# A change to a kernel

A Trainium2 kernel in raw Bass. Each change is traced through the code before it is run; then its result is given, and at the end why.

## The inputs

The reference program's inputs, by name, type and shape:

~~~text
L0_attn_hidden_states: float32 [4, 256, 512]
L0_attn_Wqkv: float32 [512, 544]
L0_attn_Wo: float32 [512, 512]
L0_ffn_router_w: float32 [512, 16]
L0_ffn_router_b: float32 [16]
L0_ffn_router_bias: float32 [16]
L0_ffn_ew1: float32 [16, 512, 128]
L0_ffn_eb1: float32 [16, 128]
L0_ffn_ew2: float32 [16, 512, 128]
L0_ffn_eb2: float32 [16, 128]
L0_ffn_ew3: float32 [16, 128, 512]
L0_ffn_eb3: float32 [16, 512]
L0_ffn_sw1: float32 [512, 256]
L0_ffn_sb1: float32 [256]
L0_ffn_sw2: float32 [512, 256]
L0_ffn_sb2: float32 [256]
L0_ffn_sw3: float32 [256, 512]
L0_ffn_sb3: float32 [512]
~~~

## The kernel

This version passes the check below. Parts that the changes do not touch are left out, as marked.

~~~python
from contextlib import ExitStack
import numpy as np
import concourse.bass as bass
from concourse import mybir
from concourse.alu_op_type import AluOpType as ALU
F32 = mybir.dt.float32
BF16 = mybir.dt.bfloat16
I32 = mybir.dt.int32
U32 = mybir.dt.uint32
ACT = mybir.ActivationFunctionType
AX_X = mybir.AxisListType.X
ds = bass.ds
P = 128
BATCH, SEQ, DIM = 4, 256, 512
TOKENS = BATCH * SEQ
NT = TOKENS // P
KC = DIM // P
# ... lines 18 to 27 left out
LAST = LEAD
# ... lines 29 to 32 left out
HEADS, HD = 32, 16
QT = SEQ // P
# ... lines 35 to 42 left out
R_MAX = R_REST + 6 + QT * STEPS
ROWS = R_MAX + 3
# ... lines 45 to 47 left out
C_ID, C_IOTA, C_PIDX, C_ROW, C_PART, C_END = 0, 128, 256, 257, 273, 275
# ... lines 49 to 58 left out
def shape_constants():
# ... lines 60 to 81 left out
    at = np.arange(SEQ)
# ... lines 83 to 89 left out
def build(nc, x_in, wqkv_in, wo_in, rw_in, rb_in, rbias_in, ew1, eb1, ew2, eb2, ew3, eb3,
          sw1, sb1, sw2, sb2, sw3, sb3, const_f, const_b, rows_q, rows_k, out):
    with ExitStack() as ctx:
        def sb(name, shape, dt=F32):
            return ctx.enter_context(nc.sbuf_tensor(name, shape, dt))
        sems = {}
        def sem(name):
            if name not in sems:
                sems[name] = ctx.enter_context(nc.semaphore(name))
            return sems[name]
# ... lines 100 to 130 left out
        ident = cf[:, C_ID:C_ID + P]
# ... lines 132 to 139 left out
        def view(kind, shape, dt=F32, at=None):
            n = int(np.prod(shape[1:]))
            words = n if dt != BF16 else (n + 1) // 2
            if at is None:
                at = used[kind]
# ... lines 145 to 206 left out
        qside = view("att", [P, 2, HEADS, SEQ], BF16)
        kT = view("att", [P, BATCH, SEQ], BF16)
        kp_at = used["att"]
        kp = view("att", [HD, 3, SEQ], BF16)
        odd = view("att", [P, SEQ])
        m3 = view("att", [P, HEADS, 3])
        nm = view("att", [P, QT, HEADS])
        mr = view("att", [QT * HEADS, P])
        mp = view("att", [QT * HEADS, 3, P], BF16)
        vv = view("att", [P, BATCH, QT, 2 * HD + 2])
        sums = (view("att", [P, SEQ], at=kp_at), view("att", [P, SEQ], at=used["att"]))
        kvT = view("att", [2 * HD, SEQ])
        used["att"] = max(used["att"], early)
        aT = [view("att", [P, KC, SEQ]) for _ in range(2)]
        xa = [a.rearrange("p c t -> p (c t)").rearrange("p (t d) -> p t d", t=QT) for a in aT[::-1]]
        xaT0 = view("att", [P, KC, SEQ])
        rest_of = xaT0[:, 0]
        inverse = xaT0[:, 1:3].rearrange("p c t -> p (c t)")[:, 0:3 * SEQ // 2].bitcast(BF16).rearrange("p (k t) -> p k t", k=3)
        pr_at = used["att"]
        pr = view("att", [P, 2, 2, 3 * 2 * P])
        xaT = (xaT0, view("att", [P, KC, SEQ], at=pr_at))
        rb = view("att", [P, 2, SEQ], at=pr_at + KC * SEQ)
# ... lines 229 to 234 stand in the diff
        ps_rank = ps[:, PS_MISC, 256:384].rearrange("p (t e) -> p t e", e=E)
# ... lines 236 to 241 stand in the diff
            return ap.to_broadcast(shape)
        e3f = xgT[0:GROWS, 0].rearrange("p c q -> p (c q)")
        e3t = xgT[0:GROWS, 1].rearrange("p c q -> p (c q)")
        block = ctx.enter_context(nc.Block())
        LN = ((range(0, NT // 2), range(NT // 2, NT)), tuple(range(QT * b, QT * (b + 1)) for b in range(BATCH)))
        ITEMS = (0, 1, None, 2, 3)
        K_RUNS = ((0, 3), (3, 2), (5, 1))
        FIRST_COUNTS = ((1, 2),) * 8 + ((2, 2),) * 2
        def first_heads(b, n):
            i = len(ITEMS) * (b - 2) + n
            at = sum(c for counts in FIRST_COUNTS[:i] for c in counts)
            half = at + FIRST_COUNTS[i][0]
# ... lines 254 to 261 stand in the diff
        def experts_in(eng, e, part):
            w = (ew1, ew2)[part]
            eng.dma_start(w12[:, e:e + EG, :, part * INTER:(part + 1) * INTER].rearrange("p e c f -> p (e c) f"),
                          w[e:e + EG].rearrange("e (c p) f -> p (e c) f", p=P)).then_inc(sem(f"ew_in{e // EG}"), 16)
        def k_rows(eng, b):
            eng.dma_start(kT[0:R_REST, b], k_dram[b].rearrange("d r t -> (d r) t")).then_inc(sem(f"q_in{b % 2}0"), 16)
# ... lines 268 to 302 left out
        def att_sp():
            sp = nc.sync
            def outs(b, items=range(len(ITEMS))):
                for n in items:
                    c = ITEMS[n]
                    sp.wait_ge(sem("parts"), len(ITEMS) * b + n + 1)
                    if c is None:
                        for at, count in K_RUNS:
                            sp.dma_start(k_dram[b, :, at:at + count], kp[:, 0:count]).then_inc(sem("k_out"), 16)
                    else:
                        sp.dma_start(q_dram[b, :, c * P:(c + 1) * P, :].rearrange("k p t -> p k t"), qp[:, :, c, :]).then_inc(sem(f"q_out{c}"), 16)
            def q_rows(b, first, last):
                p = b % 2
# ... lines 316 to 322 stand in the diff
                                 ).then_inc(sem(f"q_in{p}{0 if first == 0 else 1}"), 16)
                if first == 0:
                    sp.wait_ge(sem("k_out"), 16 * len(K_RUNS) * (b + 1))
                    k_rows(sp, b)
            def m_rows(b, half):
                p = b % 2
                heads = slice(half * HEADS // 2, (half + 1) * HEADS // 2)
                rows = [slice(q * HEADS + heads.start, q * HEADS + heads.stop) for q in range(QT)]
                sp.wait_ge(sem("m_parts"), 2 * b + half + 1)
                for q in range(QT):
                    sp.dma_start(m_dram[p, :, rows[q], :].rearrange("k r q -> r k q"), mp[rows[q]]).then_inc(sem("m_out"), 16)
                sp.wait_ge(sem("m_out"), 32 * (2 * b + half + 1))
                for q in range(QT):
                    sp.dma_start(qside[R_MAX:ROWS, p, heads, q * P:(q + 1) * P], m_dram[p, :, rows[q], :]).then_inc(sem(f"m_in{half}"), 16)
            outs(0, (0, 1, 2, 3))
            sp.wait_ge(sem("comb"), NT // 2)
            q_rows(0, 0, HEADS // 2)
# ... lines 340 to 343 left out
            sp.wait_ge(sem("comb"), NT)
# ... lines 345 to 349 left out
            def sums_of_even(p):
                b, c = p // KC, p % KC
                last = b + 1 == BATCH
                sp.wait_ge(sem("oT"), 2 * p + 1)
                if last and c == 1:
                    sp.wait_ge(sem("inverse"), b)
                if last and c >= 2:
                    sp.wait_ge(sem("normed"), 2 * b + c - 1)
                into, rows = (sums[(c + 1) % 2], slice(0, P, 2)) if last else (sums[b % 2], slice(2 * c, P, 32) if c else slice(0, P, 2))
                sp.dma_start(into[rows], aT[b % 2][rows.start + 1::rows.step, c]).then_inc(sem(f"even_sums{p % 2}"), 16)
            def odd_in(p):
                b, c = p // KC, p % KC
                last = b + 1 == BATCH
                sp.wait_ge(sem("oT"), 2 * p + 2)
                into, rows = (sums[(c + 1) % 2], slice(0, P, 2)) if last else (sums[b % 2], slice(2 * c, P, 32) if c else slice(0, P, 2))
                sp.dma_start(into[rows.start + 1::rows.step], odd[rows]).then_inc(sem(f"odd_in{p % 2}"), 16)
                sp.wait_ge(sem(f"even_sums{p % 2}"), 16 * (p // 2 + 1))
                sp.dma_start(aT[b % 2][1::2, c], odd[1::2]).then_inc(sem(f"odd_in{p % 2}"), 16)
# ... lines 368 to 385 left out
        def _(sp):
            for n in range(0, NT, 2):
                sp.dma_start(x[:, n:n + 2, :], x_in[n * P:(n + 2) * P, :].rearrange("(t p) d -> p t d", p=P)).then_inc(sem(f"x_in{n // 2}"), 16)
# ... lines 389 to 412 left out
            def link(ins):
                done[0] += 1
                ins.then_inc(sem("e3"), 1)
                pool.wait_ge(sem("e3"), done[0])
# ... lines 417 to 424 left out
            def link(ins):
                done[0] += 1
                ins.then_inc(sem("gparts"), 1)
                pool.wait_ge(sem("gparts"), done[0])
# ... lines 429 to 437 left out
        def ln_rstd(f, n):
            nc.gpsimd.wait_ge(sem("var"), 2 * f + n + 1)
            at = slice(LN[f][n][0], LN[f][n][-1] + 1)
            nc.gpsimd.tensor_tensor(rstd[:, at], varE[:, at], neghalf[:, at], ALU.pow).then_inc(sem("rstd"), 1)
        def ffn_pool(f):
# ... lines 443 to 474 left out
            last = [pool.to_reg(2 * rest + k + 1) for k in range(LAST)]
            for k, done in enumerate(last):
                pool.wait_ge(sem("rowl"), f + 1)
                pool.wait_ge(sem(f"y_sb{f}"), done)
                par = k % 2
# ... lines 480 to 486 left out
        def att_pool():
            pool = nc.gpsimd
            def parts(b, n):
# ... lines 490 to 494 left out
                pool.tensor_tensor(low[:, 2, :], r, low[:, 1, :], ALU.subtract).then_inc(sem("parts"), 1)
# ... lines 496 to 498 left out
            pool.dma_start(qside[R_REST:R_MAX, 0], rows_q).then_inc(sem("rows_in"), 16)
            pool.dma_start(kT[R_REST:ROWS], rows_k).then_inc(sem("rows_in"), 16)
# ... lines 501 to 507 left out
            parts(1, 2)
            pool.wait_ge(sem("comb"), NT)
# ... lines 510 to 528 stand in the diff
        @block.gpsimd
        def _(pool):
# ... lines 531 to 539 left out
        def xn_bank(f, t):
            return (PS_XT if f == 0 else PS_S) + t % 2
        def xnT_copy(f, t):
# ... lines 543 to 545 left out
            nc.scalar.copy(xnT[:, t].rearrange("p c q -> p (c q)"), ps[:, xn_bank(f, t), :]).then_inc(sem("xnT"), 1)
        def ffn_act(f):
# ... lines 548 to 561 left out
            act.copy(lgT[:], ps[:, PS_XT, 0:2 * P]).then_inc(sem("lgT"), 1)
            act.wait_ge(sem("lg"), f + 1)
            act.activation(t16[:].rearrange("p t e -> p (t e)"), lg[:].rearrange("p t e -> p (t e)"), ACT.Exp).then_inc(sem("rexp"), 1)
            def shared(first, last):
                for t in range(first, last):
                    if t == 4 + f:
                        for n in range(2):
                            act.wait_ge(sem("gt"), 2 * f + n + 1)
                            act.copy(gateT[:, 4 * n:4 * n + 4, :].rearrange("e t q -> e (t q)"), ps[0:GROWS, PS_XT + n, :]).then_inc(sem("gateT"), 1)
# ... lines 571 to 586 left out
            def gather_copy(j, par):
                act.wait_ge(sem(f"xgt{f}"), j + 1)
                act.copy(xgT[:, par].rearrange("p c q -> p (c q)"), ps[:, PS_XT + par, :]).then_inc(sem(f"xgT{f}"), 1)
            def silu(j, par):
                act.wait_ge(sem(f"gu{f}"), j + 1)
                act.activation(sg[:, par, 0:INTER], ps[:, PS_GU + par, 0:P], ACT.Silu, bias=ebj[:, 0, ds(j, 1)]).then_inc(sem(f"silu{f}"), 1)
            def weights_copy(j, par, e):
                if not (type(j) is int and j < 2):
                    act.wait_ge(sem(f"gu{f}"), j - 1)
                act.copy(wj[:, par].rearrange("p c f -> p (c f)"), w12[:, ds(e, 1)].rearrange("p a c f -> p (a c f)")).then_inc(sem(f"wj{f}"), 1)
# ... lines 597 to 599 left out
            act.copy(ebj[:].rearrange("p n j -> p (n j)"), ps[:, PS_HT, 0:2 * JP]).then_inc(sem("ebj"), 1)
# ... lines 601 to 624 left out
        def att_act():
# ... lines 626 to 634 left out
            def item(b, n):
                c = ITEMS[n]
                if c is None:
# ... lines 638 to 641 left out
                    act.mul(kp[:, 0, :], ps[0:HD, PS_A, 0:SEQ], HD ** -0.5)
                    act.copy(kvT[:], ps[0:2 * HD, PS_A, 0:SEQ]).then_inc(sem("kvT"), 1)
                else:
# ... lines 645 to 647 left out
                    act.copy(qp[:, 0, c, :], ps[:, PS_ST + c, 0:SEQ]).then_inc(sem("q1"), 1)
            def outputs(n):
                p = n // 2
                b, c = p // KC, p % KC
# ... lines 652 to 664 stand in the diff
                    act.wait_ge(sem("parts"), len(ITEMS) * BATCH)
                if n == 1:
                    for c in range(KC):
# ... lines 668 to 682 stand in the diff
            act.activation(mark[:, 0:1], neghalf[:, 0:1], ACT.Exp)
# ... lines 684 to 690 stand in the diff
            outputs(8 * BATCH - 1)
            for t in range(1, 4):
                xnT_copy(1, t)
            xnT_copy(1, 4)
            xnT_copy(1, 5)
        @block.scalar
        def _(act):
            act.dma_start(cf[:], const_f).then_inc(sem("cf_in"), 16)
            act.wait_ge(sem("pool_set"), 2)
            act.copy(mark[:, 0:1], neghalf[:, 0:1])
# ... lines 701 to 715 left out
        def ln_stats(f, n):
# ... lines 717 to 726 left out
            at = slice(tiles[0], tiles[-1] + 1)
            dve.tensor_scalar(varE[:, at], mv[:, at, 1], EPS, None, ALU.add).then_inc(sem("var"), 1)
        def ln_rows(f, t):
            dve = nc.vector
            dve.wait_ge(sem("rstd"), 2 * f + 1 + [t in tiles for tiles in LN[f]].index(True))
            dve.tensor_scalar(xn[:, t, :], x[:, t, :], mv[:, t, 0:1], rstd[:, t:t + 1],
                              ALU.subtract, ALU.mult).then_inc(sem("xn"), 1)
        def ffn_dve(f):
# ... lines 735 to 737 left out
            def link(ins):
                count[0] += 1
                ins.then_inc(chain, 1)
                dve.wait_ge(chain, count[0])
# ... lines 742 to 780 left out
            def scores():
                dve.wait_ge(sem("rexp"), f + 1)
                link(dve.tensor_reduce(red[:], t16[:], AX_X, ALU.add))
                link(dve.reciprocal(red[:], red[:]))
                link(dve.tensor_tensor(t16[:], t16[:], bc(red[:, :, None], [P, NT, E]), ALU.mult))
                link(dve.tensor_tensor(sc[:], t16[:], bc(rbc[:, 1:2, :], [P, NT, E]), ALU.add))
# ... lines 787 to 978 left out
        def att_norm(b):
# ... lines 980 to 983 left out
            for q in range(QT):
                t = QT * b + q
                dve.tensor_scalar(xa[b % 2][:, q, :], x[:, t, :], mv[:, t, 0:1], rstd[:, t:t + 1],
                                  ALU.subtract, ALU.mult).then_inc(sem("a_xn"), 1)
        def att_dve(pairs_x, shared_h, shared_x):
            dve = nc.vector
            link = link_a
            def rest(b, n):
# ... lines 992 to 994 left out
                if c is None:
                    dve.wait_ge(sem("kvT"), b + 1)
                    dve.scalar_tensor_tensor(out=rb[0:HD, i % 2], in0=kvT[0:HD, :], scalar=HD ** -0.5, in1=kp[:, 0, :],
                                             op0=ALU.mult, op1=ALU.subtract).then_inc(sem("rest"), 1)
                else:
                    dve.wait_ge(sem("q1"), KC * b + c + 1)
                    dve.tensor_tensor(rb[:, i % 2], ps[:, PS_ST + c, 0:SEQ], qp[:, 0, c, :], ALU.subtract).then_inc(sem("rest"), 1)
# ... lines 1002 to 1027 stand in the diff
                    dve.wait_ge(sem(f"odd_in{par}"), 64 * (b + 1))
                link(dve.reciprocal(sums[b % 2], sums[b % 2]))
                split(b)
            def invert_half(b, half):
                if half == 0:
                    for par in range(2):
# ... lines 1034 to 1046 stand in the diff
                link(dve.tensor_copy(inverse[:, 1], rest_of))
                dve.tensor_tensor(inverse[:, 2], rest_of, inverse[:, 1], ALU.subtract).then_inc(sem("inverse"), 1)
            def normalise(b, half):
                dve.wait_ge(sem("inverted"), 2 * b + half + 1)
                two = aT[b % 2][:, 2 * half:2 * half + 2].rearrange("p c t -> p (c t)")
                dve.tensor_tensor(two, ps[:, PS_A, :], two, ALU.mult).then_inc(sem("normed"), 1)
            def normalise_last(c):
# ... lines 1054 to 1056 left out
                s = sums[(c + 1) % 2]
                dve.reciprocal(s, s).then_inc(sem("a_rec"), 1)
                dve.wait_ge(sem("a_rec"), c + 1)
                dve.tensor_tensor(aT[b % 2][:, c, :], aT[b % 2][:, c, :], s, ALU.mult).then_inc(sem("normed"), 1)
            def residual(b, t):
                dve.wait_ge(sem("a_wo"), QT * b + t + 1)
                at = QT * b + t
                dve.tensor_tensor(x[:, at, :], ps[:, at_bank(b, t), :], x[:, at, :], ALU.add).then_inc(sem("att_x"), 1)
            def row_stats(t):
                dve.wait_ge(sem("att_x"), t + 1)
# ... lines 1067 to 1097 left out
            values(1)
            att_norm(3)
            rest(1, 4)
# ... lines 1101 to 1114 stand in the diff
                        maxima_signed(0, 0)
            for b in range(BATCH):
                more = b + 1 < BATCH
                for q in range(HEADS // 4):
                    n = 8 * b + q
                    if q == 0:
                        maxima_signed(b, 1)
# ... lines 1122 to 1136 stand in the diff
                        normalise(b - 1, 1)
                    if q in (5, 7) and not more:
# ... lines 1139 to 1171 stand in the diff
                        row_stats(QT * (b - 1) + 1)
                        ln_stats(1, b - 1)
            normalise_last(KC - 2)
# ... lines 1175 to 1177 left out
            for t in range(QT):
                residual(BATCH - 1, t)
# ... lines 1180 to 1193 left out
        def shared_up(f, t, parts=(0, 1)):
            pe = nc.tensor
            pair, half = t // 2, t % 2
# ... lines 1197 to 1205 left out
        def ffn_pe(f):
# ... lines 1207 to 1321 left out
            def down(j, par, e, before=None):
# ... lines 1323 to 1325 left out
                pe.matmul(ps[:, PS_Y + par, :], hj[:, par, :], w3[:, ds(e, 1), :], start=True, stop=True).then_inc(sem(f"y{f}"), 1)
# ... lines 1327 to 1361 left out
        def att_pe(shared_down):
# ... lines 1363 to 1371 left out
            def q_product(b, c, chunks=range(KC)):
# ... lines 1373 to 1378 left out
                for k in chunks:
                    ins = pe.matmul(ps[:, PS_ST + c, 0:SEQ], wq[:, k, c * P:(c + 1) * P], xaT[b % 2][:, k, :], start=(k == 0), stop=(k == KC - 1))
                if KC - 1 in chunks:
                    ins.then_inc(sem("a_q"), 1)
            def kv_product(b, chunks=range(KC)):
                if 0 in chunks and b >= 1:
                    pe.wait_ge(sem("v_in"), b)
                for k in chunks:
                    ins = pe.matmul(ps[0:2 * HD, PS_A, 0:SEQ], wkv[:, k, :], xaT[b % 2][:, k, :], start=(k == 0), stop=(k == KC - 1))
                if KC - 1 in chunks:
                    ins.then_inc(sem("a_k"), 1)
            def v_turn(b):
                pe.wait_ge(sem("kvT"), b + 1)
# ... lines 1392 to 1440 stand in the diff
                    for k in range(3):
                        ins = pe.matmul(ps[:, PS_A, c % 2 * SEQ:(c % 2 + 1) * SEQ], cb[:, B_SEL + c * P:B_SEL + (c + 1) * P], inverse[:, k],
                                        start=(k == 0), stop=(k == 2))
                ins.then_inc(sem("inverted"), 1)
# ... lines 1445 to 1450 stand in the diff
                for h in heads:
# ... lines 1452 to 1458 stand in the diff
            pe.wait_ge(sem("wqkv_in"), 32)
            for b in range(BATCH):
                for n, c in enumerate(ITEMS):
# ... lines 1462 to 1464 left out
                    else:
                        early_heads, late_heads = first_heads(b, n)
# ... lines 1467 to 1469 left out
                        first_scores(late_heads)
                    if (b, n) == (3, 1):
                        max_turn(0, 0)
# ... lines 1473 to 1482 left out
            for b in range(BATCH):
                more = b + 1 < BATCH
                for q in range(HEADS // 4):
                    n = 8 * b + q
                    if (b, q) == (0, 0):
# ... lines 1488 to 1500 stand in the diff
                        inverse_rows(b - 1, q - 4)
# ... lines 1502 to 1533 stand in the diff
                            pe.wait_ge(sem("s_max"), HEADS * BATCH)
                        if q in (5, 6):
# ... lines 1536 to 1542 stand in the diff
            xn_turn(1, 0)
            weigh(last)
            for t in range(1, 4):
                xn_turn(1, t)
            pe.wait_ge(sem("oT"), last + 1)
            out_part(BATCH - 1, 0, 1)
            for c in range(KC - 2):
                out_part(BATCH - 1, 1, c)
            for t in range(QT):
                out_part(BATCH - 1, t, KC - 2)
            xn_turn(1, 4)
# ... lines 1554 to 1560 stand in the diff
        def _(pe):
            pe.wait_ge(sem("cf_in"), 16)
# ... lines 1563 to 1585 left out
~~~

## The check

Each version is built for the chip and then run in the instruction-level simulator with its race detector on. The run must end, and the outputs must be finite and agree with the reference within bounds. A version can fail by a data race, a semaphore race, a deadlock, NaN or inf, wrong values, a read of memory that it has not written, or a refusal by the build. The simulator fills memory that was never written with NaN and refuses most reads of bytes that still belong to an earlier tile. The race detector takes semaphore waits and drains, with what follows from them, as order. Queue order serves between TensorE's matmuls and transposes, except in the row-tile case below; on another engine it does not order a compute instruction's write after an earlier compute instruction's read, whatever the distance. It also counts as data races, when nothing orders them, two engines on one PSUM bank and 32-partition quadrant, reads included; two matmuls from different row tiles of one tiling mode into one bank and quadrant; and two Pool instructions in which different Q7 cores both read or both write the same 16 partitions, the cores being counted from each operand's start partition. A wait on an engine's compute instruction covers its earlier compute instructions. Most reads of SBUF or PSUM bytes last written under another tensor's name are refused, padding included.

## Change 1, to the kernel above

~~~diff
--- before.py
+++ after.py
@@ -229,6 +229,8 @@
         qp = view("att", [P, 3, KC, SEQ], BF16, at=pr_at + 2 * 3 * 2 * P)
         def pr_blocks(par, pair):
             return pr[:, par, pair, :].rearrange("p (n h q) -> p n h q", n=3, h=2)
+        def pr_pairs(par):
+            return pr[:, par].rearrange("p a (n h q) -> p a n h q", n=3, h=2)
         ps = ctx.enter_context(nc.psum_tensor("ps", [P, 8, 512], F32))
         PS_GU, PS_HT, PS_Y, PS_XT, PS_MISC = 0, 2, 3, 5, 7
         ps_logit = ps[:, PS_MISC, 0:256].rearrange("p (c j e) -> p j c e", c=2, j=NT // 2)[:, :, :, 0:E]
@@ -236,6 +238,11 @@
         ps_count = ps[:, PS_MISC, 384:384 + E]
         ps_list = ps[:, PS_MISC, 416:416 + 2 * JP]
         PS_ST, PS_S, PS_O, PS_A = 0, 4, 6, 7
+        UNITS = 3
+        S_BANKS = range(3, 6)
+        ps_o = ps[:, PS_O, 0:SEQ]
+        def ps_max(n):
+            return ps[0:QT * HEADS, PS_O if n else PS_S, 0:P]
         def z_bank(t):
             return PS_HT if t == 7 else PS_Y + t % 2
         def bc(ap, shape):
@@ -254,8 +261,8 @@
             return range(at, half), range(half, half + FIRST_COUNTS[i][1])
         def xa_bank(b, t):
             return PS_S + t if b < 2 else PS_S
-        def m_bank(b, half):
-            return PS_S if (b, half) == (0, 0) else PS_A
+        def s_bank(b, h):
+            return PS_S + 1 + h % 2 if b == 0 else S_BANKS[(HEADS * (b - 1) + h) % len(S_BANKS)]
         def at_bank(b, t):
             return PS_S + 1 - t if b + 2 == BATCH else PS_O if b + 1 == BATCH and t == 1 else PS_A
         Q_INS = (16 * (len(QPART) + 1), 16 * len(QPART))
@@ -316,7 +323,7 @@
                 for c in range(first // 8, last // 8):
                     sp.wait_ge(sem(f"q_out{c}"), 16 * (b + 1))
                 if b >= 2:
-                    sp.wait_ge(sem("st_done"), HEADS // 2 * (b - 2) + last // 2)
+                    sp.wait_ge(sem("st_done"), UNITS * (8 * (b - 2) + last // 4))
                 for r in range(len(QPART)):
                     sp.dma_start(qside[r:R_REST:SPREAD, p, first:last],
                                  q_dram[b, QPART[r], first * HD:last * HD].rearrange("(h d) t -> d h t", d=HD)
@@ -510,19 +517,52 @@
             for n in range(3, len(ITEMS)):
                 parts(1, n)
             pool.dma_start(qside[R_REST:R_MAX, 1], rows_q).then_inc(sem("rows1_in"), 16)
+            def maxima_parts(b, half):
+                n = 2 * b + half
+                pool.wait_ge(sem("m_read"), n + 1)
+                pool.tensor_tensor(mr[:], mr[:], mp[:, 0, :], ALU.subtract).then_inc(sem("m_chain"), 1)
+                pool.wait_ge(sem("m_chain"), 2 * n + 1)
+                pool.tensor_copy(mp[:, 1, :], mr[:]).then_inc(sem("m_chain"), 1)
+                pool.wait_ge(sem("m_chain"), 2 * n + 2)
+                pool.tensor_tensor(mp[:, 2, :], mr[:], mp[:, 1, :], ALU.subtract).then_inc(sem("m_parts"), 1)
+            def inverse_parts(b):
+                pool.wait_ge(sem("inverted_sums"), b + 1)
+                if b >= 1:
+                    pool.wait_ge(sem("inverted"), 2 * b)
+                pool.tensor_copy(inverse[:, 0], sums[b % 2]).then_inc(sem("split"), 1)
+                pool.wait_ge(sem("split"), 3 * b + 1)
+                pool.tensor_tensor(rest_of, sums[b % 2], inverse[:, 0], ALU.subtract).then_inc(sem("split"), 1)
+                pool.wait_ge(sem("split"), 3 * b + 2)
+                pool.tensor_copy(inverse[:, 1], rest_of).then_inc(sem("split"), 1)
+                pool.wait_ge(sem("split"), 3 * b + 3)
+                pool.tensor_tensor(inverse[:, 2], rest_of, inverse[:, 1], ALU.subtract).then_inc(sem("inverse"), 1)
             for b in (2, 3):
                 for n in range(len(ITEMS)):
+                    if (b, n) == (3, 2):
+                        maxima_parts(0, 0)
                     parts(b, n)
-            def later_zero(n):
-                for pair in range(2):
-                    pool.wait_ge(sem("exp"), 2 * n + pair + 1)
-                    diagonal = pr_blocks(n % 2, pair)[:, 0:3:2]
-                    pool.affine_select(diagonal, diagonal, [[0, 2], [0, 2], [1, P]], ALU.is_ge, 0.0,
-                                       base=0, channel_multiplier=-1).then_inc(sem("sel"), 1)
+            def later_zero(n, unit):
+                pool.wait_ge(sem("exp"), UNITS * n + unit + 1)
+                if unit < 2:
+                    diagonal = pr_blocks(n % 2, unit)[:, 0]
+                    shape = [[0, 2], [1, P]]
+                else:
+                    diagonal = pr_pairs(n % 2)[:, :, 2]
+                    shape = [[0, 2], [0, 2], [1, P]]
+                pool.affine_select(diagonal, diagonal, shape, ALU.is_ge, 0.0,
+                                   base=0, channel_multiplier=-1).then_inc(sem("sel"), 1)
             for b in range(BATCH):
                 for q in range(HEADS // 4):
-                    later_zero(8 * b + q)
-                    if q == 3 and b >= 2:
+                    later_zero(8 * b + q, 0)
+                    later_zero(8 * b + q, 1)
+                    if q == 0:
+                        maxima_parts(b, 1)
+                    if q == 4 and b + 1 < BATCH:
+                        maxima_parts(b + 1, 0)
+                    later_zero(8 * b + q, 2)
+                    if q == 2 and b >= 1 and b + 1 < BATCH:
+                        inverse_parts(b - 1)
+                    if q == 4 and b >= 2:
                         ln_rstd(1, b - 2)
             ln_rstd(1, 2)
             ln_rstd(1, 3)
@@ -652,13 +692,23 @@
                 act.wait_ge(sem("pv"), n + 1)
                 if n % 2 == 0:
                     if b >= 2 and c == 0:
+                        act.wait_ge(sem("a_low"), b - 1)
+                    if b >= 2 and c == 2:
                         act.wait_ge(sem("a_wo"), QT * (b - 1))
-                    act.copy(aT[b % 2][:, c, :], ps[:, PS_O, 0:SEQ]).then_inc(sem("oT"), 1)
+                    act.copy(aT[b % 2][:, c, :], ps_o).then_inc(sem("oT"), 1)
                 else:
                     if p >= 1:
                         act.wait_ge(sem(f"odd_in{(p - 1) % 2}"), 32 * ((p - 1) // 2 + 1))
-                    act.copy(odd[:], ps[:, PS_O, 0:SEQ]).then_inc(sem("oT"), 1)
-            def exps(n):
+                    act.copy(odd[:], ps_o).then_inc(sem("oT"), 1)
+            def maxima_out(b, half):
+                n = 2 * b + half
+                act.wait_ge(sem("m_t"), n + 1)
+                if n >= 1:
+                    act.wait_ge(sem("m_parts"), n)
+                    act.wait_ge(sem("m_out"), 32 * n)
+                act.copy(mp[:, 0, :], ps_max(n))
+                act.copy(mr[:], ps_max(n)).then_inc(sem("m_read"), 1)
+            def exps_ready(n):
                 if n == 0:
                     act.wait_ge(sem("a_q"), KC * BATCH)
                     act.wait_ge(sem("a_k"), BATCH)
@@ -668,15 +718,19 @@
                         act.wait_ge(sem(f"q_out{c}"), 16 * BATCH)
                 if n >= 2:
                     act.wait_ge(sem("pv"), n - 1)
-                for pair in range(2):
-                    act.wait_ge(sem("st_done"), 2 * n + pair + 1)
-                    bank = PS_ST + 2 * pair
-                    act.activation(pr[:, n % 2, pair, :], ps[:, bank:bank + 2, :].rearrange("p a b -> p (a b)")[:, 0:768], ACT.Exp).then_inc(sem("exp"), 1)
+            def exp_unit(n, unit):
+                act.wait_ge(sem("st_done"), UNITS * n + unit + 1)
+                if unit < 2:
+                    act.activation(pr[:, n % 2, unit, 0:2 * SEQ], ps[:, PS_ST + unit, :], ACT.Exp).then_inc(sem("exp"), 1)
+                else:
+                    act.activation(pr[:, n % 2, :, 2 * SEQ:], ps[:, PS_ST + unit, :].rearrange("p (a q) -> p a q", a=2), ACT.Exp).then_inc(sem("exp"), 1)
             xa_copy(0, (0, 1))
             for b in range(BATCH):
                 for n in range(len(ITEMS)):
                     if n == 4 and b + 1 < BATCH:
                         xa_copy(b + 1, (0,) if b == 2 else (0, 1))
+                    if (b, n) == (3, 2):
+                        maxima_out(0, 0)
                     item(b, n)
                 if b == 2:
                     xa_copy(b + 1, (1,))
@@ -684,7 +738,14 @@
             for b in range(BATCH):
                 for q in range(HEADS // 4):
                     n = 8 * b + q
-                    exps(n)
+                    exps_ready(n)
+                    exp_unit(n, 0)
+                    exp_unit(n, 1)
+                    if q == 0:
+                        maxima_out(b, 1)
+                    if q == 4 and b + 1 < BATCH:
+                        maxima_out(b + 1, 0)
+                    exp_unit(n, 2)
                     if n >= 1:
                         outputs(n - 1)
             xnT_copy(1, 0)
@@ -1002,26 +1063,18 @@
             def values(b):
                 dve.wait_ge(sem("a_v"), b + 1)
                 dve.tensor_copy(vv[:, b, :, 1:2 * HD:2], ps[:, PS_A, SEQ:SEQ + QT * 2 * HD].rearrange("p (t d) -> p t d", t=QT)[:, :, HD:]).then_inc(sem("v_in"), 1)
-            def maxima(b, h, bank):
+            def maxima(b, h):
                 dve.wait_ge(sem("s_done"), HEADS * b + h + 1)
-                dve.tensor_reduce(m3[:, h:h + 1, :], ps[:, bank, 0:3 * P].rearrange("p (n k) -> p n k", n=3),
+                dve.tensor_reduce(m3[:, h:h + 1, :], ps[:, s_bank(b, h), 0:3 * P].rearrange("p (n k) -> p n k", n=3),
                                   AX_X, ALU.max).then_inc(sem("s_max"), 1)
             def maxima_signed(b, half):
                 hs = slice(half * HEADS // 2, (half + 1) * HEADS // 2)
                 dve.wait_ge(sem("s_max"), HEADS * b + hs.stop)
+                if 2 * b + half >= 1:
+                    dve.wait_ge(sem("m_t"), 2 * b + half)
                 link(dve.tensor_tensor(m3[:, hs, 1], m3[:, hs, 1], m3[:, hs, 2], ALU.max))
                 dve.tensor_scalar(nm[:, 0, hs], m3[:, hs, 0], -1.0, None, ALU.mult)
                 dve.tensor_scalar(nm[:, 1, hs], m3[:, hs, 1], -1.0, None, ALU.mult).then_inc(sem("m_nm"), 1)
-            def maxima_parts(b, half):
-                n = 2 * b + half
-                dve.wait_ge(sem("m_t"), n + 1)
-                if n >= 1:
-                    dve.wait_ge(sem("m_out"), 32 * n)
-                src = ps[0:QT * HEADS, m_bank(b, half), 0:P]
-                link(dve.tensor_copy(mp[:, 0, :], src))
-                link(dve.tensor_tensor(mr[:], src, mp[:, 0, :], ALU.subtract))
-                link(dve.tensor_copy(mp[:, 1, :], mr[:]))
-                dve.tensor_tensor(mp[:, 2, :], mr[:], mp[:, 1, :], ALU.subtract).then_inc(sem("m_parts"), 1)
             def invert(b):
                 for par in range(2):
                     dve.wait_ge(sem(f"even_sums{par}"), 32 * (b + 1))
@@ -1034,13 +1087,9 @@
                         dve.wait_ge(sem(f"even_sums{par}"), 32 * (b + 1))
                         dve.wait_ge(sem(f"odd_in{par}"), 64 * (b + 1))
                 at = sums[b % 2][:, half * P:(half + 1) * P]
-                link(dve.reciprocal(at, at))
-            def split_high(b):
-                link(dve.tensor_copy(inverse[:, 0], sums[b % 2]))
-                link(dve.tensor_tensor(rest_of, sums[b % 2], inverse[:, 0], ALU.subtract))
-            def split_low():
-                link(dve.tensor_copy(inverse[:, 1], rest_of))
-                dve.tensor_tensor(inverse[:, 2], rest_of, inverse[:, 1], ALU.subtract).then_inc(sem("inverse"), 1)
+                ins = dve.reciprocal(at, at)
+                if half == 1:
+                    ins.then_inc(sem("inverted_sums"), 1)
             def split(b):
                 link(dve.tensor_copy(inverse[:, 0], sums[b % 2]))
                 link(dve.tensor_tensor(rest_of, sums[b % 2], inverse[:, 0], ALU.subtract))
@@ -1101,14 +1150,12 @@
             for b in (2, 3):
                 for n in range(len(ITEMS)):
                     early_heads, late_heads = first_heads(b, n)
-                    if (b, n) == (3, 2):
-                        maxima_parts(0, 0)
                     for h in early_heads:
-                        maxima(0, h, PS_S + 1 + h % 2)
-                    maxima(0, late_heads[0], PS_S + 1 + late_heads[0] % 2)
+                        maxima(0, h)
+                    maxima(0, late_heads[0])
                     rest(b, n)
                     for h in late_heads[1:]:
-                        maxima(0, h, PS_S + 1 + h % 2)
+                        maxima(0, h)
                     if n == 3:
                         values(b)
                     if (b, n) == (3, 0):
@@ -1122,15 +1169,15 @@
                     if q == 4 and more:
                         maxima_signed(b + 1, 0)
                     if more:
-                        maxima(b + 1, 4 * q, PS_S)
-                        maxima(b + 1, 4 * q + 1, PS_S + 1)
+                        maxima(b + 1, 4 * q)
+                        maxima(b + 1, 4 * q + 1)
+                    if q == 2 and b >= 2:
+                        residual(b - 2, 1)
                     if q == 2 and b >= 1:
                         if more:
                             invert_half(b - 1, 0)
                         else:
                             invert(b - 1)
-                    if q == 3 and b >= 1 and more:
-                        split_high(b - 1)
                     if q == 7 and b >= 1 and more:
                         residual(b - 1, 0)
                     if q == 4 and not more:
@@ -1139,33 +1186,25 @@
                         normalise_last(q // 2 - 2)
                     if q == 6 and not more:
                         residual(b - 1, 0)
-                    if q == 0 and b >= 2:
-                        residual(b - 2, 1)
                     if more:
-                        maxima(b + 1, 4 * q + 2, PS_S)
-                        maxima(b + 1, 4 * q + 3, PS_S + 1)
-                    if q == 0:
-                        maxima_parts(b, 1)
+                        maxima(b + 1, 4 * q + 2)
+                        maxima(b + 1, 4 * q + 3)
                     if q == 2 and b >= 1 and more:
                         invert_half(b - 1, 1)
-                    if q == 3 and b >= 1 and more:
-                        split_low()
                     if q == 3 and not more:
                         normalise(b - 1, 0)
                     if q == 4 and b >= 1 and more:
                         normalise(b - 1, 0)
                     if q == 5 and b >= 1 and more:
                         normalise(b - 1, 1)
-                    if q == 4 and more:
-                        maxima_parts(b + 1, 0)
                     if q == 7 and b >= 1:
                         row_stats(QT * (b - 1))
-                    if q == 1 and b >= 2:
+                    if q == 3 and b >= 2:
                         row_stats(QT * (b - 2) + 1)
                         ln_stats(1, b - 2)
                     if b + 1 == BATCH and q in (3, 4, 5, 6):
                         if q == 3:
-                            dve.wait_ge(sem("st_done"), HEADS // 2 * b)
+                            dve.wait_ge(sem("st_done"), UNITS * 8 * b)
                         ln_rows(1, q - 3)
                     if b + 1 == BATCH and q == 7:
                         residual(b - 1, 1)
@@ -1392,49 +1431,59 @@
                 for q in range(QT):
                     ins = pe.transpose(ps[:, PS_A, SEQ + q * 2 * HD:SEQ + (q + 1) * 2 * HD], kvT[:, q * P:(q + 1) * P], cf[0:2 * HD, C_ID:C_ID + 2 * HD])
                 ins.then_inc(sem("a_v"), 1)
-            def scores(b, h, bank):
+            def scores(b, h):
                 p = b % 2
-                n = HEADS * b + h
-                if n >= 2:
-                    pe.wait_ge(sem("s_max"), HEADS if b == 1 and h < 2 else n - 1)
+                if b == 0 and h >= 2:
+                    pe.wait_ge(sem("s_max"), h - 1)
+                if b >= 1:
+                    pe.wait_ge(sem("s_max"), max(HEADS, HEADS * b + h - len(S_BANKS) + 1))
                 if h % (HEADS // 2) == 0:
                     half = h // (HEADS // 2)
                     if (b, half) != (1, 1):
                         pe.wait_ge(sem(f"q_in{p}{half}"), Q_INS[half] * (b // 2 + 1 if half == 0 or p == 0 else 1))
-                o = ps[:, bank, :]
+                o = ps[:, s_bank(b, h), :]
                 pe.matmul(o.rearrange("p (n k) -> p n k", k=P)[:, 0:3:2, :], identb, mask, start=True, stop=True)
                 pe.matmul(o[:, 0:P], qside[0:R_MAX, p, h, 0:P], kT[0:R_MAX, b, 0:P], start=False, stop=True, skip_group_check=True)
                 pe.matmul(o[:, P:3 * P], qside[0:R_MAX, p, h, P:2 * P], kT[0:R_MAX, b, :], start=False, stop=True,
                           skip_group_check=True).then_inc(sem("s_done"), 1)
-            def scores_t(b, g):
-                n = 16 * b + g
-                if n >= 2:
-                    pe.wait_ge(sem("exp"), n - 1)
-                if g % 8 == 0:
-                    pe.wait_ge(sem(f"m_in{g // 8}"), 32 * (b + 1))
+            def scores_t(b, q, unit):
+                n = 8 * b + q
+                if n >= 1:
+                    pe.wait_ge(sem("exp"), UNITS * (n - 1) + unit + 1)
+                if q % 4 == 0 and unit == 0:
+                    pe.wait_ge(sem(f"m_in{q // 4}"), 32 * (b + 1))
                 p = b % 2
-                bank = PS_ST + 2 * (g % 2)
-                pe.matmul(ps[:, bank, :].rearrange("p (t h q) -> p h t q", t=QT, h=2), kT[0:ROWS, b, 0:P],
-                          qside[0:ROWS, p, 2 * g:2 * g + 2, :].rearrange("r h (t q) -> r h t q", t=QT), start=True, stop=True)
-                pe.matmul(ps[:, bank + 1, 0:2 * P], kT[0:ROWS, b, P:2 * P], qside[0:ROWS, p, 2 * g:2 * g + 2, P:2 * P],
-                          start=True, stop=True).then_inc(sem("st_done"), 1)
+                o = ps[:, PS_ST + unit, :]
+                if unit < 2:
+                    h = 4 * q + 2 * unit
+                    ins = pe.matmul(o.rearrange("p (t h q) -> p h t q", t=QT, h=2), kT[0:ROWS, b, 0:P],
+                                    qside[0:ROWS, p, h:h + 2, :].rearrange("r h (t q) -> r h t q", t=QT), start=True, stop=True)
+                else:
+                    ins = pe.matmul(o.rearrange("p (h q) -> p h q", h=4), kT[0:ROWS, b, P:2 * P],
+                                    qside[0:ROWS, p, 4 * q:4 * q + 4, P:2 * P], start=True, stop=True)
+                ins.then_inc(sem("st_done"), 1)
             def weigh(n):
                 b = n // 8
-                pe.wait_ge(sem("sel"), 2 * n + 2)
+                pe.wait_ge(sem("sel"), UNITS * (n + 1))
                 if n >= 1:
                     pe.wait_ge(sem("oT"), n)
+                if n == 0 or n % 4 == 3:
+                    pe.wait_ge(sem("m_read"), min((n + 1) // 4 + 2, 2 * BATCH))
                 for k in range(QT):
                     for h in range(4):
-                        o = ps[32 * h:32 * h + 32, PS_O, k * P:SEQ].rearrange("p (t q) -> p t q", q=P)
+                        o = ps_o[32 * h:32 * h + 32, k * P:SEQ].rearrange("p (t q) -> p t q", q=P)
                         ins = pe.matmul(o, vv[:, b, k, 1 - n % 2:1 - n % 2 + 2 * HD], pr_blocks(n % 2, h // 2)[:, k * QT:(k + 1) * QT - k, h % 2, :],
                                         start=(k == 0), stop=True, skip_group_check=True)
                 ins.then_inc(sem("pv"), 1)
             def max_turn(b, half):
                 pe.wait_ge(sem("m_nm"), 2 * b + half + 1)
-                pe.transpose(ps[0:QT * HEADS, m_bank(b, half), 0:P], nm[:].rearrange("p t h -> p (t h)"), ident).then_inc(sem("m_t"), 1)
+                if b >= 1:
+                    pe.wait_ge(sem("oT"), 8 * b - 1 if half else 8 * b - 5)
+                pe.transpose(ps_max(2 * b + half), nm[:].rearrange("p t h -> p (t h)"), ident).then_inc(sem("m_t"), 1)
             def inverse_rows(b, half):
                 pe.wait_ge(sem("inverse"), b + 1)
-                pe.wait_ge(sem("m_parts"), min(2 * b + 4 + half, 2 * BATCH))
+                if half == 0 and b >= 1:
+                    pe.wait_ge(sem("att_x"), QT * b)
                 if half == 1:
                     pe.wait_ge(sem("normed"), 2 * b + 1)
                 for c in (2 * half, 2 * half + 1):
@@ -1445,6 +1494,8 @@
             def out_part(b, t, c):
                 pe.wait_ge(sem("normed"), 2 * b + 2 if b + 1 < BATCH else 2 * b + c + 1)
                 ins = pe.matmul(ps[:, at_bank(b, t), :], aT[b % 2][:, c, t * P:(t + 1) * P], wo[:, c, :], start=(c == 0), stop=(c == KC - 1))
+                if (t, c) == (1, 1) and b + 2 < BATCH:
+                    ins.then_inc(sem("a_low"), 1)
                 if c == KC - 1:
                     ins.then_inc(sem("a_wo"), 1)
             def first_scores(heads):
@@ -1452,7 +1503,7 @@
                     if h == 0:
                         pe.wait_ge(sem("a_xaT"), QT * 2)
                         pe.wait_ge(sem("rows_in"), 32)
-                    scores(0, h, PS_S + 1 + h % 2)
+                    scores(0, h)
             for t in range(QT):
                 xa_turn(0, t)
             shared_down(NT - 1)
@@ -1488,13 +1539,13 @@
                         pe.wait_ge(sem("rows1_in"), 16)
                     if (b, q) == (1, 1):
                         pe.wait_ge(sem("wo_in"), 32)
-                    if (b, q) == (0, 0):
-                        pe.wait_ge(sem("m_parts"), 1)
                     if more:
-                        scores(b + 1, 4 * q, PS_S)
-                    scores_t(b, 2 * q)
+                        scores(b + 1, 4 * q)
+                    scores_t(b, q, 0)
                     if more:
-                        scores(b + 1, 4 * q + 1, PS_S + 1)
+                        scores(b + 1, 4 * q + 1)
+                    if q in (0, 1) and b >= 2:
+                        out_part(b - 2, 1, q + 2)
                     if q in (3, 4) and not more:
                         inverse_rows(b - 1, q - 3)
                     if q in (4, 5) and b >= 1 and more:
@@ -1502,32 +1553,28 @@
                     if q == 6 and b >= 1 and more:
                         out_part(b - 1, 0, 0)
                         out_part(b - 1, 0, 1)
+                    if q == 7 and b >= 1 and more:
+                        out_part(b - 1, 0, 3)
                     if more:
-                        scores(b + 1, 4 * q + 2, PS_S)
-                    scores_t(b, 2 * q + 1)
+                        scores(b + 1, 4 * q + 2)
+                    scores_t(b, q, 1)
+                    if q == 0:
+                        max_turn(b, 1)
+                    if q == 4 and more:
+                        max_turn(b + 1, 0)
                     if more:
-                        scores(b + 1, 4 * q + 3, PS_S + 1)
+                        scores(b + 1, 4 * q + 3)
+                    scores_t(b, q, 2)
                     if n == 1:
                         pe.wait_ge(sem("s_max"), HEADS)
                     if n >= 1:
                         weigh(n - 1)
-                    if q == 0:
-                        if b >= 2:
-                            pe.wait_ge(sem("att_x"), QT * (b - 1))
-                        max_turn(b, 1)
-                    if q == 4 and more:
-                        if b == 0:
-                            pe.wait_ge(sem("m_parts"), 2)
-                        else:
-                            pe.wait_ge(sem("normed"), 2 * b - 1)
-                        max_turn(b + 1, 0)
                     if b >= 1 and more:
                         if q == 6:
                             out_part(b - 1, 0, 2)
-                            out_part(b - 1, 0, 3)
                         if q == 7:
                             pe.wait_ge(sem("att_x"), QT * (b - 1) + 1)
-                            for c in range(KC):
+                            for c in range(2):
                                 out_part(b - 1, 1, c)
                     if not more:
                         if q == 5:
@@ -1536,7 +1583,6 @@
                             for c in range(KC):
                                 out_part(b - 1, q - 5, c)
                         if q == 7:
-                            pe.wait_ge(sem("m_parts"), 2 * b + 2)
                             out_part(b, 0, 0)
             last = 8 * BATCH - 1
             pe.wait_ge(sem("att_x"), QT * (BATCH - 1))
@@ -1554,7 +1600,7 @@
             xn_turn(1, 5)
             for t in range(QT):
                 out_part(BATCH - 1, t, KC - 1)
-            pe.wait_ge(sem("exp"), 2 * 8 * BATCH)
+            pe.wait_ge(sem("exp"), UNITS * 8 * BATCH)
             shared_up(1, 0)
             shared_up(1, 1, (0,))
         @block.tensor
~~~

### Trace

**1. Hunks in order.**
- `pr_pairs`: a view of `pr` over both pairs.
- `UNITS = 3`, `S_BANKS` 3 to 5, `ps_o`, and `ps_max` (bank 4 for n = 0, else bank 6).
- `s_bank` replaces the bank arguments. `m_bank` goes.
- SP `q_rows`: new `st_done` count.
- Pool: `maxima_parts`, `inverse_parts`, three-unit `later_zero`, and `ln_rstd` moved from q 3 to q 4.
- ACT: `a_low` and `a_wo` waits in `outputs`, `maxima_out`, `exp_unit`.
- DVE: maxima and split work removed, `m_t` wait added, `inverted_sums` added, residual and stats moved later.
- PE: `scores`, `scores_t` in three units, waits in `weigh`, `max_turn`, `inverse_rows`, and `out_part` spread out.

**2. Unit shapes.** Units 0 and 1 fill bank 0 or 1 with (t h q) = 2·2·128 = 512 fp32, one bank. They go to `pr[:, n % 2, unit, 0:2 * SEQ]`, block indices 0 and 1. Unit 2 writes four heads by 128 = 512 into bank 2. Its exp splits into a = 2 by 256, into columns 512 to 767 of each pair. Head 4q+2a+h lands at pair a, place h, where `weigh` reads `pr_blocks(n % 2, h // 2)[..., h % 2]`. The diagonal blocks are index 0 (units 0, 1) and index 2 (unit 2). The select patterns `[[0, 2], [1, P]]` and `[[0, 2], [0, 2], [1, P]]` match their views.

**3. Unit counts.** `scores_t` at n = 1, unit 0 waits exp 1, and n = 31, unit 2 waits 93. Each is the exp that read that bank last. `weigh(0)` waits sel 3, and `weigh(31)` waits 96. In `q_rows`, last = 16 at b = 2 gives 3·4 = 12, so heads 0 to 15 of batch 0 are read. `ln_rows` waits 72 = 3·24. `exps_ready` keeps pv n-1, so `pr[n % 2]` is free of `weigh(n-2)`.

**4. Does a score bank get overwritten before its maximum?** For b ≥ 1, global head g uses bank 3 + (g-32) % 3 and waits s_max g-2, which includes head g-3. Head 35 waits 33. Head 64 gets index 32 % 3 = 2, continuing the rotation after head 63's index 1. Bank 3 formerly held the q product for c = 3. Head 32 waits s_max 32, and DVE issues head 31's maximum after `rest(3,4)`, which itself waited `q1`. Bank 4 holds `max_turn(0,0)`, read by ACT. Head 33 is issued after `scores_t(0,0,0)`, whose m_in0 wait follows m_out, m_parts and m_read. Removing the explicit m_parts 1 wait therefore exposes nothing.

**5. Bank 6 shared by `ps_o` and maxima.** `max_turn(b,1)` at n = 8b comes after `weigh(8b-2)` and waits oT 8b-1: exact. `max_turn(b+1,0)` at n = 8b+4 comes after `weigh(8b+2)` and waits 8(b+1)-5 = 8b+3: exact. In batch 0, bank 6 held odd heads of the first scores. `m_nm` 2 follows s_max 32, which covers DVE's reads. In the other direction, `weigh(0)` waits m_read 2, `weigh(3)` 3, `weigh(7)` 4, `weigh(23)` 8, `weigh(27)` min(9, 8) = 8. Each names the turn just made.

**6. Can these waits form a cycle?** At n = 8b, PE issues units 0 and 1, then the turn, then unit 2. ACT takes exp 0, exp 1, `maxima_out`, exp 2. Pool takes select 0, select 1, parts, select 2. The orders agree. ACT's wait for m_out 32n could block before `outputs(n-1)`. It concerns the preceding half's rows, whose m_in the current or an earlier unit 0 already needed, so SP has issued that DMA. At (3,2) ACT waits `m_t` 1, PE having turned at (3,1) after DVE signed heads 0 to 15. Pool's `parts(3,2)` follows without feeding that chain. The rest of SP's loop order is left out.

**7. `mp`, `mr`, `nm`, `m3`.** ACT writes `mp[:, 0, :]` and `mr`, with m_read on the second copy covering both. Their reuse is held by m_parts n and m_out 32n. Pool's chain has two increments per call, with waits 2n+1 and 2n+2: right. Operands are SBUF only, starting at partition 0. Does removing DVE's `maxima_parts` uncover `nm`? The added `m_t` wait of 2b+half closes that. `m3` is also a write after a read on one queue. `maxima(b+1,16)` waits s_done issued after PE's `max_turn(b,1)`, which waited the m_nm following the reads; half 0 is held the same way by the q = 4 turn, and batch 0's half 0 by the turn at (3,1).

**8. Inverse on Pool.** The in-place reciprocals' increment is on the second half and covers the first. `inverse_parts(0)` runs at b = 1, q = 2, and `(1)` at b = 2, q = 2 after inverted 2. Split waits 3b+1 to 3b+3 fit three increments. The bytes alias `xaT0`. Pool already waited exps that follow a_q 16, so PE's and ACT's uses are over. SP rewrites `sums[0]` after oT 17, hence after `weigh(16)` and its sel 51, a Pool instruction later than the reads. `sums[1]` is rewritten after oT 25, likewise. Batch 2 still splits on DVE. `normalise(1,1)` waited inverted 4 first, so Pool's `inverse` increments precede DVE's third and cannot be swapped with it.

**9. Bank 7 and the split output products.** `out_part(b-1,1,0..1)` runs at q = 7, and chunks 2, 3 at the next batch's q = 0, 1. Maxima no longer touch bank 7, and scores stay in 3 to 5, so the group stays intact. The residual at q = 2 waits a_wo from q = 1. `inverse_rows(1,0)` waits att_x 2, and `(2,0)` at b = 3, q = 3 waits 4: both residuals of the earlier batch. Half 1 keeps the normed wait. `out_part(b-1,0,3)` at q = 7 precedes DVE's residual wait, and chunks of t = 1 wait att_x 2(b-1)+1. `out_part(3,0,0)` waits normed 7, past the last read of bank 7 by `normalise(2,1)`, so the dropped m_parts wait is unneeded.

**10. Is `aT` overwritten while chunks 2, 3 are still to be read?** At b = 2, c = 0 ACT waits a_low 1, set by `(t, c) == (1, 1)`. By then chunks 0 and 1 have been read for both t. c = 2 waits a_wo 2, after chunk 3 of t = 1. For b = 3 the values are 2 and 4, issued at b = 2, q = 7 and b = 3, q = 1, before outputs 24 and 28 need them. No cycle.

**11. Statistics.** `ln_stats(1,0)` is at b = 2, q = 3, and Pool's `ln_rstd(1,0)` at q = 4. Batch 1's rstd comes at b = 3, q = 4, before `ln_rows(1,2)` at q = 5. At the end, banks 4 and 5 take batch 2's products after s_max 128. Bank 6 takes `out_part(3,1,c)` after oT 32.

**12. Weighing.** No printed line fails. The riskiest new access is the maxima transpose in bank 6 between two weighings. It is closed before by the oT wait in `max_turn` and after by the m_read wait in `weigh`. The residual risk lies in unseen SP ordering and unseen helpers. The forecast is that the version passes.

Verdict before the run: it passes the check (chance of passing: 83 in 100).

### Result

The version passed the check.

## Why change 1 passed

A near version failed with a data race:

~~~text
PsumBankConflict: PSUM bank conflict (core 0): Activation READ(ps) and the earlier PE WRITE(ps) both use PSUM bank 3, partitions 0-31, and nothing orders them: the earlier instruction is PE instruction #677 and engine Activation is only synchronized with PE instructions through #673.
Prior Instruction I-4470 :  PE Matmult wait:S[m_read]>=1 out=[dt.float32@ps_set+1792:[[4096, 64], [1, 128]]] in=[dt.float32@cf_set:[[275, 128], [1, 128]], dt.float32@arena_set+9440:[[16672, 128], [1, 64]]] start_tensor_calc=True stop_tensor_calc=True is_transpose=True tile_size=(128, 64) tile_position=(0, 0)  update:S[m_t]++1
[cut]
~~~

From that version to this one (the hunks that bear on the fault; 9 others are left out):

~~~diff
--- before.py
+++ after.py
@@ -236,8 +238,10 @@
         ps_count = ps[:, PS_MISC, 384:384 + E]
         ps_list = ps[:, PS_MISC, 416:416 + 2 * JP]
-        PS_ST, PS_S, PS_A = 0, 4, 7
-        S_BANKS = 3
-        ps_o = ps[:, PS_ST + 1, SEQ:2 * SEQ]
-        ps_max = ps[0:QT * HEADS, PS_ST + 3, SEQ:SEQ + P]
+        PS_ST, PS_S, PS_O, PS_A = 0, 4, 6, 7
+        UNITS = 3
+        S_BANKS = range(3, 6)
+        ps_o = ps[:, PS_O, 0:SEQ]
+        def ps_max(n):
+            return ps[0:QT * HEADS, PS_O if n else PS_S, 0:P]
         def z_bank(t):
             return PS_HT if t == 7 else PS_Y + t % 2
@@ -697,7 +707,7 @@
                     act.wait_ge(sem("m_parts"), n)
                     act.wait_ge(sem("m_out"), 32 * n)
-                act.copy(mp[:, 0, :], ps_max)
-                act.copy(mr[:], ps_max).then_inc(sem("m_read"), 1)
-            def exps(n):
+                act.copy(mp[:, 0, :], ps_max(n))
+                act.copy(mr[:], ps_max(n)).then_inc(sem("m_read"), 1)
+            def exps_ready(n):
                 if n == 0:
                     act.wait_ge(sem("a_q"), KC * BATCH)
@@ -709,8 +719,10 @@
                 if n >= 2:
                     act.wait_ge(sem("pv"), n - 1)
-                for pair in range(2):
-                    act.wait_ge(sem("st_done"), 2 * n + pair + 1)
-                    bank = PS_ST + 2 * pair
-                    act.activation(pr[:, n % 2, pair, :], ps[:, bank:bank + 2, :].rearrange("p a b -> p (a b)")[:, 0:768], ACT.Exp).then_inc(sem("exp"), 1)
+            def exp_unit(n, unit):
+                act.wait_ge(sem("st_done"), UNITS * n + unit + 1)
+                if unit < 2:
+                    act.activation(pr[:, n % 2, unit, 0:2 * SEQ], ps[:, PS_ST + unit, :], ACT.Exp).then_inc(sem("exp"), 1)
+                else:
+                    act.activation(pr[:, n % 2, :, 2 * SEQ:], ps[:, PS_ST + unit, :].rearrange("p (a q) -> p a q", a=2), ACT.Exp).then_inc(sem("exp"), 1)
             xa_copy(0, (0, 1))
             for b in range(BATCH):
@@ -1432,21 +1447,27 @@
                 pe.matmul(o[:, P:3 * P], qside[0:R_MAX, p, h, P:2 * P], kT[0:R_MAX, b, :], start=False, stop=True,
                           skip_group_check=True).then_inc(sem("s_done"), 1)
-            def scores_t(b, g):
-                n = 16 * b + g
-                if n >= 2:
-                    pe.wait_ge(sem("exp"), n - 1)
-                if g % 8 == 0:
-                    pe.wait_ge(sem(f"m_in{g // 8}"), 32 * (b + 1))
+            def scores_t(b, q, unit):
+                n = 8 * b + q
+                if n >= 1:
+                    pe.wait_ge(sem("exp"), UNITS * (n - 1) + unit + 1)
+                if q % 4 == 0 and unit == 0:
+                    pe.wait_ge(sem(f"m_in{q // 4}"), 32 * (b + 1))
                 p = b % 2
-                bank = PS_ST + 2 * (g % 2)
-                pe.matmul(ps[:, bank, :].rearrange("p (t h q) -> p h t q", t=QT, h=2), kT[0:ROWS, b, 0:P],
-                          qside[0:ROWS, p, 2 * g:2 * g + 2, :].rearrange("r h (t q) -> r h t q", t=QT), start=True, stop=True)
-                pe.matmul(ps[:, bank + 1, 0:2 * P], kT[0:ROWS, b, P:2 * P], qside[0:ROWS, p, 2 * g:2 * g + 2, P:2 * P],
-                          start=True, stop=True).then_inc(sem("st_done"), 1)
+                o = ps[:, PS_ST + unit, :]
+                if unit < 2:
+                    h = 4 * q + 2 * unit
+                    ins = pe.matmul(o.rearrange("p (t h q) -> p h t q", t=QT, h=2), kT[0:ROWS, b, 0:P],
+                                    qside[0:ROWS, p, h:h + 2, :].rearrange("r h (t q) -> r h t q", t=QT), start=True, stop=True)
+                else:
+                    ins = pe.matmul(o.rearrange("p (h q) -> p h q", h=4), kT[0:ROWS, b, P:2 * P],
+                                    qside[0:ROWS, p, 4 * q:4 * q + 4, P:2 * P], start=True, stop=True)
+                ins.then_inc(sem("st_done"), 1)
             def weigh(n):
                 b = n // 8
-                pe.wait_ge(sem("sel"), 2 * n + 2)
+                pe.wait_ge(sem("sel"), UNITS * (n + 1))
                 if n >= 1:
                     pe.wait_ge(sem("oT"), n)
+                if n == 0 or n % 4 == 3:
+                    pe.wait_ge(sem("m_read"), min((n + 1) // 4 + 2, 2 * BATCH))
                 for k in range(QT):
                     for h in range(4):
@@ -1457,7 +1478,7 @@
             def max_turn(b, half):
                 pe.wait_ge(sem("m_nm"), 2 * b + half + 1)
-                if 2 * b + half >= 1:
-                    pe.wait_ge(sem("m_read"), 2 * b + half)
-                pe.transpose(ps_max, nm[:].rearrange("p t h -> p (t h)"), ident).then_inc(sem("m_t"), 1)
+                if b >= 1:
+                    pe.wait_ge(sem("oT"), 8 * b - 1 if half else 8 * b - 5)
+                pe.transpose(ps_max(2 * b + half), nm[:].rearrange("p t h -> p (t h)"), ident).then_inc(sem("m_t"), 1)
             def inverse_rows(b, half):
                 pe.wait_ge(sem("inverse"), b + 1)
@@ -1537,13 +1558,16 @@
                     if more:
                         scores(b + 1, 4 * q + 2)
-                    scores_t(b, 2 * q + 1)
-                    if more:
-                        scores(b + 1, 4 * q + 3)
-                    if n >= 1:
-                        weigh(n - 1)
+                    scores_t(b, q, 1)
                     if q == 0:
                         max_turn(b, 1)
                     if q == 4 and more:
                         max_turn(b + 1, 0)
+                    if more:
+                        scores(b + 1, 4 * q + 3)
+                    scores_t(b, q, 2)
+                    if n == 1:
+                        pe.wait_ge(sem("s_max"), HEADS)
+                    if n >= 1:
+                        weigh(n - 1)
                     if b >= 1 and more:
                         if q == 6:
~~~

The easiest place to break is the bank that holds the transposed maxima, between an exponential's read by ScalarE and the transpose's write by TensorE. Here `ps_max(n)` takes `PS_O if n else PS_S`, so bank 6 or bank 4, while `exp_unit` reads only banks 0 to 2 (`PS_ST + unit`).

Within the attention loop the other user of bank 6 is `ps_o`. `max_turn` waits `8 * b - 1 if half else 8 * b - 5` on `oT` (for `b >= 1`), and `weigh` waits on `m_read`. In batch 0, `m_nm` 2 follows all 32 `s_max`, which frees bank 6 of the first scores.

The near version put `ps_max` in `PS_ST + 3`, columns from 256: element 1792, as the message prints. Its writer waits `m_read` 1, so it is `max_turn(0, 1)`. The reader is likely the second `exps(0)` activation, over banks 2 and 3. Its last wait on TensorE is for `st_done` 2, which comes before the transpose, and `max_turn` there waits only for `m_nm` and `m_read`, so nothing orders them.

The deciding rule is that two engines on one bank and quadrant need order even at other columns; the check and the Trainium skill's PSUM page both state it.

On a chip. No chip run of this version is shown, and a pass in the simulator leaves that open.

The trace in hindsight. The forecast was right. Step 5 decided it, with step 2 putting the exponentials in banks 0, 1 and 2, though no step asked expressly whether an exponential shares the maxima's bank.

Step 5 has one false clause: "Each names the turn just made". For `weigh(27)`, issued at n = 28, `more` is false and no turn is made there; `m_read` 8 belongs to the turn at n = 24. Its other values recount correctly: 2, 3, 4 and 8 for `weigh(0)`, `(3)`, `(7)` and `(23)`. The counts in steps 3, 4, 8, 9, 10 and 11 recount as written.

Step 6 rested partly on left-out SP order; the pass settles that doubt for the simulator, as it does step 12's unseen helpers.

To carry over. When a change moves a small PSUM result into another bank, list every engine access to that whole bank and quadrant, other columns included, and find the wait that orders each pair in both directions.
